# A change to a kernel

A Trainium2 kernel in Tile for eight cores. Each change is traced through the code before it is run; then its result is given, and at the end why.

## The inputs

From the reference program:

~~~python
kernel_name = 'mk_adj_preln_d1_adj_r2_899ddf'
_drawn_inputs = setup_float32
def setup_float32(seed: int=0):
    np.random.seed(seed)
    _w = jnp.asarray
    def _rec_inputs():
        import jax
        import jax.numpy as jnp
        _gk = jax.random.key(0)
        x = 7.22e-05 + 1 * jax.random.normal(jax.random.fold_in(_gk, 1), (4096, 512), jnp.float32)
        _a = jax.random.bernoulli(jax.random.fold_in(_gk, 2), 0.000976562, (4096, 4096))
        _af = _a.astype(jnp.float32)
        adj = _af
        return (x, adj)
    x, adj = _rec_inputs()
    def _L0_gnn_setup():
        import jax, jax.numpy as jnp
        import numpy as np
        N = 4096
        D = 512
        key = jax.random.key(0)
        ks = jax.random.split(key, 13)
        w_scale = 1.0 / np.sqrt(D)
        inp = {'query': jax.random.normal(ks[0], (N, D), dtype=jnp.float32), 'key': jax.random.normal(ks[1], (N, D), dtype=jnp.float32), 'value': jax.random.normal(ks[2], (N, D), dtype=jnp.float32), 'adj_matrix': jax.random.randint(ks[3], (N, N), 0, 2).astype(jnp.float32), 'Wq': jax.random.normal(ks[4], (D, D), dtype=jnp.float32) * w_scale, 'bq': jax.random.normal(ks[5], (D,), dtype=jnp.float32) * 0.01, 'Wk': jax.random.normal(ks[6], (D, D), dtype=jnp.float32) * w_scale, 'bk': jax.random.normal(ks[7], (D,), dtype=jnp.float32) * 0.01, 'Wv': jax.random.normal(ks[8], (D, D), dtype=jnp.float32) * w_scale, 'bv': jax.random.normal(ks[9], (D,), dtype=jnp.float32) * 0.01, 'Wm': jax.random.normal(ks[10], (D, D), dtype=jnp.float32) * w_scale, 'bm': jax.random.normal(ks[11], (D,), dtype=jnp.float32) * 0.01}
        return inp
    _L0_gnn_all = _L0_gnn_setup()
    _L0_gnn_in = {k: v for k, v in _L0_gnn_all.items() if k in ('key', 'value', 'Wq', 'bq', 'Wk', 'bk', 'Wv', 'bv', 'Wm', 'bm')}
    del _L0_gnn_all
    return {'x': x, 'adj': adj, 'L0_gnn_key': _L0_gnn_in['key'], 'L0_gnn_value': _L0_gnn_in['value'], 'L0_gnn_Wq': _L0_gnn_in['Wq'], 'L0_gnn_bq': _L0_gnn_in['bq'], 'L0_gnn_Wk': _L0_gnn_in['Wk'], 'L0_gnn_bk': _L0_gnn_in['bk'], 'L0_gnn_Wv': _L0_gnn_in['Wv'], 'L0_gnn_bv': _L0_gnn_in['bv'], 'L0_gnn_Wm': _L0_gnn_in['Wm'], 'L0_gnn_bm': _L0_gnn_in['bm']}
def setup_float32(seed=0):
    import zlib
    import numpy as np
    out = dict(_drawn_inputs(seed))
    spreads = {}
    factors = {'L0_gnn_bq': 45.838, 'L0_gnn_bk': 64.0, 'L0_gnn_bv': 6.794, 'L0_gnn_bm': 6.348}
    for name, (base, spread) in spreads.items():
        noise = np.random.default_rng([zlib.crc32(name.encode()), seed]).standard_normal(out[name].shape)
        drawn = base * np.exp(spread * noise) if base else spread * noise
        out[name] = jnp.asarray(drawn.astype(out[name].dtype))
    for name, factor in factors.items():
        out[name] = (out[name] * factor).astype(out[name].dtype)
    return out
def setup_inputs():
    return {k: jnp.asarray(v).astype(jnp.bfloat16) for k, v in setup_float32(0).items()}
~~~

## The kernel

This version passes the check below.

~~~python
import contextlib
import ml_dtypes
import numpy as np
import concourse.bass as bass
from concourse import mybir
CORES = ("core_a", "core_b", "hbm")
def input_shard_spec():
    return {
        "x": (CORES, None),
        "adj": (CORES, None),
        "L0_gnn_Wk": (None, CORES),
        "L0_gnn_Wv": (None, ("core_a", "core_b")),
        "L0_gnn_Wm": ("hbm", None),
    }
def kernel(tc, ins, outs):
    nc = tc.nc
    bf = mybir.dt.bfloat16
    f32 = mybir.dt.float32
    ALU = mybir.AluOpType
    ACT = mybir.ActivationFunctionType
    ENG = mybir.EngineType
    P = 128
    N, D = 4096, 512
    NB = 4
    DC = D // P
    W = 1024
    NJ = N // W
    MC = N // P
    H = 256
    E = D // 8
    GROUPS = [list(range(8))]
    DOWN, UP = 1e-9, 1e9
    QS = DOWN / 64.0
    TINY = 1e-5 * DOWN
    u16 = mybir.dt.uint16
    out = outs[0]
    x, adj = ins["x"], ins["adj"]
    key, value = ins["L0_gnn_key"], ins["L0_gnn_value"]
    Wq, bq = ins["L0_gnn_Wq"], ins["L0_gnn_bq"]
    Wk, bk = ins["L0_gnn_Wk"], ins["L0_gnn_bk"]
    Wv, bv = ins["L0_gnn_Wv"], ins["L0_gnn_bv"]
    Wm, bm = ins["L0_gnn_Wm"], ins["L0_gnn_bm"]
    eye = nc.inline_tensor(np.eye(P, dtype=ml_dtypes.bfloat16), name="eye")
    ALL = {ENG.PE, ENG.SP, ENG.Pool, ENG.DVE, ENG.Activation}
    with contextlib.ExitStack() as st:
        const = st.enter_context(tc.sbuf_pool(name="const", bufs=1))
        work = st.enter_context(tc.sbuf_pool(name="work", bufs=2))
        zpool = st.enter_context(tc.sbuf_pool(name="zpool", bufs=3))
        ps_s = st.enter_context(tc.psum_pool(name="ps_s", bufs=1))
        ps_u = st.enter_context(tc.psum_pool(name="ps_u", bufs=2))
        ps_m = st.enter_context(tc.psum_pool(name="ps_m", bufs=2))
        st.enter_context(tc.manual_schedule(engines=ALL))
        def ctile(shape, dt, name, tag=None):
            return const.tile(shape, dt, name=name, tag=tag or name)
        turn = [0]
        def two_banks(shape):
            turn[0] ^= 1
            return ps_s.tile(shape, f32, name=f"ps{turn[0]}")
        x_sb = ctile([P, NB, D], bf, "x_sb")
        xr = x[:, :].rearrange("(b p) d -> p b d", p=P)
        Wq_sb = ctile([P, DC, D], bf, "Wq_sb")
        Wk_sb = ctile([P, DC, E], bf, "Wk_sb")
        Wqr = Wq[:, :].rearrange("(c p) d -> p c d", p=P)
        bcol = [ctile([P, DC], bf, f"bcol{i}") for i in range(3)]
        bm_bc = ctile([P, D], bf, "bm_bc")
        ident = ctile([P, P], bf, "ident")
        partA = ctile([P, DC, E], bf, "partA")
        A = ctile([P, DC, 8, E], bf, "A")
        partb = ctile([P, 1], bf, "partb")
        colb = ctile([P, 8, 1], bf, "colb")
        warm = ctile([P, 512], bf, "warm")
        eps = ctile([P, 1], f32, "eps")
        def load_bias(i, t, eng=nc.gpsimd):
            with nc.allow_non_contiguous_dma(reason="bias columns"):
                eng.dma_start(out=bcol[i][:], in_=t[:].rearrange("(c p) -> p c", p=P))
        nc.sync.dma_start(out=x_sb[:, 0:2, :], in_=xr[:, 0:2, :])
        nc.scalar.dma_start(out=Wk_sb[:], in_=Wk[:, :].rearrange("(c p) d -> p c d", p=P))
        nc.sync.dma_start(out=Wq_sb[:, 0:2, :], in_=Wqr[:, 0:2, :])
        nc.sync.dma_start(out=Wq_sb[:, 2:4, :], in_=Wqr[:, 2:4, :])
        load_bias(0, bq, nc.sync)
        nc.sync.dma_start(out=x_sb[:, 2:4, :], in_=xr[:, 2:4, :])
        keyT = [ctile([P, DC, W], bf, f"keyT{j}") for j in range(NJ)]
        adj_sb = [ctile([P, N], bf, f"adj{b}") for b in range(NB)]
        def load_key(i):
            nc.sync.dma_start_transpose(out=keyT[i // 2][:, :, (i % 2) * 512:(i % 2 + 1) * 512],
                                        in_=key[i * 512:(i + 1) * 512, :])
        def load_adj(b, j, eng=nc.sync):
            js = slice(j * W, (j + 1) * W)
            eng.dma_start(out=adj_sb[b][:, js], in_=adj[b * P:(b + 1) * P, js])
        val = [ctile([P, 8, D], bf, f"val{j}") for j in range(4)]
        WmT = ctile([P, DC, H], bf, "WmT")
        Wv_sb = ctile([P, DC, P], bf, "Wv_sb")
        def load_val(j, eng=nc.sync):
            eng.dma_start(out=val[j][:], in_=value[j * W:(j + 1) * W, :].rearrange("(c p) d -> p c d", p=P))
        nc.vector.memset(warm[:], 0.0)
        nc.vector.memset(eps[:], 1e-5)
        def heat(n):
            for i in range(n):
                pw = ps_u.tile([P, 512], f32, name="pu")
                nc.tensor.matmul(pw[:], warm[:, 0:P], warm[:], start=True, stop=True)
        stats = ctile([P, NB, 6], f32, "stats")
        mv = ctile([P, NB, 2], f32, "mv")
        rstd = ctile([P, NB], f32, "rstd")
        nmr = ctile([P, NB], f32, "nmr")
        hT = ctile([P, DC, D], bf, "hT")
        def norm_stats(bs):
            n = slice(bs[0], bs[-1] + 1)
            for b in bs:
                nc.vector.bn_stats(out=stats[:, b, :], in_=x_sb[:, b, :])
            for b in bs:
                nc.vector.bn_aggr(out=mv[:, b, :], in_=stats[:, b, :])
            nc.scalar.activation(rstd[:, n], mv[:, n, 1], ACT.Sqrt, bias=eps[:])
        def norm_apply(bs):
            n = slice(bs[0], bs[-1] + 1)
            nc.vector.reciprocal(rstd[:, n], rstd[:, n])
            nc.vector.scalar_tensor_tensor(out=nmr[:, n], in0=mv[:, n, 0], scalar=-1.0, in1=rstd[:, n],
                                           op0=ALU.mult, op1=ALU.mult)
            hs = []
            for b in bs:
                h = work.tile([P, D], bf, name="h", bufs=4)
                nc.vector.tensor_scalar(h[:], x_sb[:, b, :], rstd[:, b:b + 1], nmr[:, b:b + 1], op0=ALU.mult, op1=ALU.add)
                hs.append(h)
            return hs
        def flip(b, h, dve):
            pt = ps_m.tile([P, D], bf, name="pt")
            for c in range(DC):
                nc.tensor.transpose(pt[:, c * P:(c + 1) * P], h[:, c * P:(c + 1) * P], ident[:])
            to, at = hT[:, :, b * P:(b + 1) * P], pt[:].rearrange("p (c n) -> p c n", c=DC)
            if dve:
                nc.vector.tensor_scalar(to, at, 0.0, None, op0=ALU.max)
            else:
                nc.scalar.activation(to, at, ACT.Relu)
        with tc.collective(replica_groups=GROUPS, shared_outs=[A[:], colb[:]], sems=2) as cc:
            nc.gpsimd.dma_start(out=ident[:], in_=eye[:, :])
            load_bias(1, bk)
            heat(8)
            norm_stats([0, 1])
            h01 = norm_apply([0, 1])
            pa = [two_banks([P, 2, D]) for _ in range(2)]
            for half in range(2):
                for d in range(DC):
                    for c in (2 * half, 2 * half + 1):
                        nc.tensor.matmul(pa[d // 2][:, d % 2, 0:E], Wq_sb[:, c, d * P:(d + 1) * P], Wk_sb[:, c, :],
                                         start=c == 0, stop=c == DC - 1)
                    if half == 1 and d % 2 == 1:
                        nc.scalar.copy(partA[:, d - 1:d + 1, :], pa[d // 2][:, :, 0:E])
            inc = cc.remote_dma_broadcast_einops(A[:], partA[:], remote_sem=cc.sems[0], repeat="R p c e -> S p c R e")
            pc = ps_m.tile([P, 12], f32, name="pt")
            for k in range(2):
                for c in range(DC):
                    nc.tensor.matmul(pc[k * E:(k + 1) * E, 0:1], Wk_sb[:, c, :], bcol[0][:, c:c + 1],
                                     start=c == 0, stop=c == DC - 1)
            nc.scalar.copy(partb[:], pc[:, 0:1])
            incb = cc.remote_dma_broadcast_einops(colb[:], partb[:], remote_sem=cc.sems[1], repeat="R p f -> S p R f")
            cc.wait_inc(cc.sems[0], inc, acquire=[A[:]])
            cc.wait_inc(cc.sems[1], incb, acquire=[colb[:]])
        load_adj(0, 0, nc.scalar)
        load_adj(1, 0, nc.scalar)
        bq_bc = ctile([P, DC, P], bf, "bq_bc")
        nc.gpsimd.tensor_copy(bq_bc[:], bcol[0][:, :].unsqueeze(2).to_broadcast([P, DC, P]))
        flip(0, h01[0], True)
        flip(1, h01[1], False)
        heat(2)
        norm_stats([2, 3])
        pc = ps_u.tile([P, 8], f32, name="pu")
        for d in range(DC):
            for c in range(DC):
                nc.tensor.matmul(pc[:, d:d + 1], Wq_sb[:, c, d * P:(d + 1) * P], bcol[1][:, c:c + 1], start=c == 0, stop=c == DC - 1)
        for c in range(DC):
            nc.tensor.matmul(pc[:, 4:5], bq_bc[:, c, :], bcol[1][:, c:c + 1], start=c == 0, stop=c == DC - 1)
        heat(3)
        wcol = ctile([P, DC], bf, "wcol")
        nc.vector.tensor_copy(wcol[:], pc[:, 0:4])
        bqk = ctile([P, DC + 1], f32, "bqk")
        nc.vector.tensor_scalar(bqk[:, DC:], pc[:, 4:5], QS, None, op0=ALU.mult)
        h23 = norm_apply([2, 3])
        for k in range(2):
            ks = slice(k * E, (k + 1) * E)
            nc.vector.tensor_scalar(bqk[ks, 0:DC], colb[ks, k::2, 0], QS, None, op0=ALU.mult)
        for j in range(NJ):
            load_key(2 * j)
            if j:
                load_adj(0, j)
            load_key(2 * j + 1)
            if j:
                load_adj(1, j)
            if j == 2:
                load_adj(2, 0)
        load_adj(2, 1)
        nc.sync.dma_start_transpose(out=WmT[:], in_=Wm[:, :])
        nc.sync.dma_start(out=Wv_sb[:], in_=Wv[:, :].rearrange("(c p) d -> p c d", p=P))
        nc.sync.dma_start(out=adj_sb[2][:, 2 * W:], in_=adj[2 * P:3 * P, 2 * W:])
        load_val(0)
        qkT = ctile([P, DC, D], bf, "qkT")
        cst = ctile([P, NB], f32, "cst")
        def query(h2):
            ns = slice(h2 * 2 * P, (h2 + 1) * 2 * P)
            pb = ps_m.tile([P, 2], f32, name="pt")
            for b in (0, 1):
                for c in range(DC):
                    nc.tensor.matmul(pb[:, b:b + 1], hT[:, c, ns.start + b * P:ns.start + (b + 1) * P], wcol[:, c:c + 1],
                                     start=c == 0, stop=c == DC - 1)
            nc.scalar.activation(cst[:, 2 * h2:2 * h2 + 2], pb[:], ACT.Identity, bias=bqk[:, DC:], scale=QS)
            pq = [(ps_m if d % 2 else ps_u).tile([P, 2 * P], f32, name="pt" if d % 2 else "pu") for d in range(DC)]
            for d in range(DC):
                for c in range(DC):
                    nc.tensor.matmul(pq[d][:], A[:, c, 2 * d:2 * d + 2, :].rearrange("p r e -> p (r e)"), hT[:, c, ns], start=c == 0, stop=c == DC - 1)
                if d % 2 == 0:
                    nc.vector.tensor_scalar(qkT[:, d, ns], pq[d][:], QS, bqk[:, d:d + 1], op0=ALU.mult, op1=ALU.add)
                else:
                    nc.scalar.activation(qkT[:, d, ns], pq[d][:], ACT.Identity, bias=bqk[:, d:d + 1], scale=QS)
        zb = [None] * NB
        mx = ctile([P, NB, NJ], f32, "mx")
        nm = ctile([P, NB], bf, "nm")
        sm = ctile([P, NB, NJ], f32, "sm")
        rinv = ctile([P, NB], f32, "rinv")
        def bank_half(ps, b, j, half):
            hs = slice(half * 512, (half + 1) * 512)
            for c in range(DC):
                nc.tensor.matmul(ps[:, hs], qkT[:, c, b * P:(b + 1) * P], keyT[j][:, c, hs],
                                 start=c == 0, stop=c == DC - 1)
        def scores(b, j, how=None):
            ps = two_banks([P, W])
            bank_half(ps, b, j, 0)
            bank_half(ps, b, j, 1)
            masks(b, j, ps, how)
        def masks(b, j, ps, how=None):
            if j == 0:
                zb[b] = zpool.tile([P, N], bf, name="zb") if b < 3 else ctile([P, N], bf, "z3", "keyT0")
            js = slice(j * W, (j + 1) * W)
            s = work.tile([P, W], bf, name="s", bufs=5)
            if how == "dve":
                nc.vector.scalar_tensor_tensor(out=s[:], in0=ps[:], scalar=cst[:, b:b + 1], in1=adj_sb[b][:, js],
                                               op0=ALU.add, op1=ALU.mult)
            else:
                nc.scalar.activation(s[:], ps[:], ACT.Identity, bias=cst[:, b:b + 1])
                eng = nc.gpsimd if how == "pool" else nc.vector
                eng.tensor_tensor(out=s[:], in0=s[:], in1=adj_sb[b][:, js], op=ALU.mult)
            pending.append((b, j, s))
            advance()
        pending = []
        halves = []
        def advance(lag=1):
            new = None
            if len(pending) > lag:
                b, j, t = pending.pop(0)
                m = work.tile([P, W], bf, name="m", bufs=3)
                nc.vector.tensor_scalar(m[:].bitcast(u16), t[:].bitcast(u16), 0x7FFF, None, op0=ALU.bitwise_and)
                new = (b, j, t, m)
            if halves:
                masked()
            if new:
                nc.vector.tensor_scalar(new[3][:], new[3][:], TINY, None, op0=ALU.is_lt)
                halves.append(new)
        def masked():
            b, j, t, m = halves.pop(0)
            js = slice(j * W, (j + 1) * W)
            nc.vector.tensor_tensor_reduce(out=zb[b][:, js], in0=t[:], in1=m[:], scale=UP,
                                           scalar=-3e38 if j == 0 else mx[:, b, j - 1:j],
                                           op0=ALU.subtract, op1=ALU.max, accum_out=mx[:, b, j:j + 1])
            if j == NJ - 1:
                nc.vector.tensor_scalar(nm[:, b:b + 1], mx[:, b, NJ - 1:NJ], -1.0, None, op0=ALU.mult)
        probs_T = [ctile([P, MC, P], bf, f"PT{i}") for i in range(NB)]
        def expo(b, j):
            js = slice(j * W, (j + 1) * W)
            nc.scalar.activation(zb[b][:, js], zb[b][:, js], ACT.Exp, bias=nm[:, b:b + 1], accum_out=sm[:, b, j:j + 1])
            nc.sync.dma_start_transpose(out=probs_T[b][:, j * 8:(j + 1) * 8, :], in_=zb[b][:, js])
        def norm_sum(b):
            nc.vector.reduce_sum(rinv[:, b:b + 1], sm[:, b, :], axis=mybir.AxisListType.X)
            nc.vector.reciprocal(rinv[:, b:b + 1], rinv[:, b:b + 1])
        query(0)
        flip(2, h23[0], True)
        flip(3, h23[1], False)
        query(1)
        spare = ctile([P, 1], f32, "spare")
        nc.scalar.activation(spare[:], eps[:], ACT.Exp)
        pair = [two_banks([P, W]) for _ in range(2)]
        for half in range(2):
            for b in range(2):
                bank_half(pair[b], b, 0, half)
        masks(0, 0, pair[0])
        masks(1, 0, pair[1], "pool")
        load_bias(2, bv)
        nc.gpsimd.dma_start(out=bm_bc[:], in_=bm[:].partition_broadcast(P))
        scores(0, 1, "pool")
        scores(1, 1, "pool")
        scores(0, 2, "pool")
        scores(1, 2, "pool")
        scores(2, 0, "pool")
        scores(2, 1, "pool")
        scores(0, 3)
        advance(0)
        scores(1, 3, "pool")
        advance(0)
        advance(0)
        share = ctile([P, H + 2], bf, "share")
        shares = ctile([P, 8, H + 2], bf, "shares", "adj0")
        pb = ps_m.tile([P, H], f32, name="pt")
        for c in range(DC):
            nc.tensor.matmul(pb[:], Wv_sb[:, c, :], WmT[:, c, :], start=c == 0, stop=c == DC - 1)
        nc.scalar.copy(share[:, 0:H], pb[:])
        pb = ps_m.tile([P, 2], f32, name="pt")
        for k in range(2):
            for c in range(DC):
                nc.tensor.matmul(pb[:, k:k + 1], WmT[:, c, k * P:(k + 1) * P], bcol[2][:, c:c + 1], start=c == 0, stop=c == DC - 1)
        nc.scalar.copy(share[:, H:], pb[:])
        with tc.collective(replica_groups=GROUPS, shared_outs=[shares[:]], sems=1) as cc:
            inc = cc.remote_dma_broadcast_einops(shares[:], share[:], remote_sem=cc.sems[0], repeat="R p f -> S p R f")
            cc.wait_inc(cc.sems[0], inc, acquire=[shares[:]])
        nc.gpsimd.dma_start(out=adj_sb[3][:], in_=adj[3 * P:4 * P, :])
        scores(2, 2, "pool")
        expo(0, 0)
        expo(0, 1)
        scores(2, 3, "dve")
        expo(0, 2)
        expo(0, 3)
        scores(3, 0, "pool")
        load_val(1)
        load_val(2)
        load_val(3)
        expo(1, 0)
        scores(3, 1, "dve")
        expo(1, 1)
        expo(1, 2)
        scores(3, 2, "pool")
        expo(1, 3)
        scores(3, 3, "dve")
        expo(2, 0)
        advance(0)
        advance(0)
        expo(2, 1)
        expo(2, 2)
        expo(2, 3)
        for j in range(NJ):
            expo(3, j)
        every = [ctile([P, 8, D], bf, f"every{b}", f"adj{b + 1}") for b in range(3)]
        last = ctile([P, 8, D], bf, "last", "keyT1")
        outr = out[:, :].rearrange("(r b p) f -> b p r f", r=8, p=P)
        outl = out[:, :].rearrange("(r b p) f -> b p r f", r=8, p=64)
        def attend_first(b):
            uT = work.tile([P, DC, P], bf, name="uT128")
            pu = [ps_u.tile([P, P], f32, name="pu") for _ in range(2)] + [ps_m.tile([P, P], f32, name="pt") for _ in range(2)]
            for m in range(MC):
                for i in range(DC):
                    nc.tensor.matmul(pu[i][:], val[m // 8][:, m % 8, i * P:(i + 1) * P], probs_T[b][:, m, :],
                                     start=m == 0, stop=m == MC - 1)
            for i in range(DC):
                nc.vector.tensor_copy(uT[:, i, :], pu[i][:])
            return uT
        def attend(b, n0, n, engines, after=()):
            uT = work.tile([P, DC, n], bf, name=f"uT{n}")
            for i in range(DC):
                pu = ps_u.tile([P, n], f32, name="pu")
                for m in range(MC):
                    nc.tensor.matmul(pu[:], val[m // 8][:, m % 8, i * P:(i + 1) * P], probs_T[b][:, m, n0:n0 + n],
                                     start=m == 0, stop=m == MC - 1)
                if engines[i] == "v":
                    nc.vector.tensor_copy(uT[:, i, :], pu[:])
                else:
                    nc.scalar.copy(uT[:, i, :], pu[:])
                if i < len(after) and after[i]:
                    after[i]()
            return uT
        def rows(b, p0, n, uT, n0):
            po = ps_m.tile([P, 2, H], f32, name="pt")[p0:p0 + n]
            for c in range(DC):
                nc.tensor.matmul(po, uT[:, c, n0:n0 + n], shares[:, 2 * c:2 * c + 2, 0:H], start=c == 0, stop=c == DC - 1)
            mine = work.tile([P, D], bf, name="mine")[p0:p0 + n]
            nc.vector.scalar_tensor_tensor(out=mine, in0=po.rearrange("p a f -> p (a f)"), scalar=rinv[p0:p0 + n, b:b + 1],
                                           in1=xb[p0:p0 + n, b, :], op0=ALU.mult, op1=ALU.add)
            return mine
        xb = ctile([P, NB, D], bf, "xb", "A")
        brow = ctile([P, D], f32, "brow", "Wq_sb")
        col_bc = ctile([P, 2, 2, P], bf, "col_bc", "bq_bc")
        nc.gpsimd.tensor_copy(col_bc[:], shares[:, 0:2, H:].unsqueeze(3).to_broadcast([P, 2, 2, P]))
        uT0 = attend_first(0)
        pb = ps_m.tile([P, D], f32, name="pt")
        for k in range(4):
            nc.tensor.matmul(pb[:, k * P:(k + 1) * P], col_bc[:, k // 2, k % 2, :], ident[:], start=True, stop=True)
        nc.vector.tensor_tensor(out=brow[:], in0=pb[:], in1=bm_bc[:], op=ALU.add)
        for b in range(NB):
            nc.gpsimd.tensor_tensor(out=xb[:, b, :], in0=x_sb[:, b, :], in1=brow[:], op=ALU.add)
        for b in range(NB):
            norm_sum(b)
        m0 = []
        uT1 = attend(1, 0, P, "ssss", (lambda: m0.append(rows(0, 0, P, uT0, 0)),))
        m0 = m0[0]
        with tc.collective(replica_groups=GROUPS, shared_outs=[e[:] for e in every + [last]], sems=5) as cc:
            def send(k, dst, mine):
                inc = cc.remote_dma_broadcast_einops(dst, mine, remote_sem=cc.sems[k], repeat="R p f -> S p R f")
                cc.wait_inc(cc.sems[k], inc, acquire=[dst])
            def out_block(b, m):
                send(b, every[b][:], m)
                nc.sync.dma_start(out=outr[b], in_=every[b][:])
            def out_rows(b, uT):
                out_block(b, rows(b, 0, P, uT, 0))
            def out_half(i, uT):
                m = rows(3, i * 64, 64, uT, 0)
                send(3 + i, last[i * 64:i * 64 + 64], m)
                nc.sync.dma_start(out=outl[6 + i], in_=last[i * 64:i * 64 + 64])
            out_block(0, m0)
            out_rows(1, uT1)
            uT2 = attend(2, 0, P, "ssss")
            uT3 = attend(3, 0, 64, "ssss", (lambda: out_rows(2, uT2),))
            uT4 = attend(3, 64, 64, "ssss", (lambda: out_half(0, uT3),))
            out_half(1, uT4)
~~~

## The check

Each version is built for the chip and then run in the instruction-level simulator with its race detector on. The run must end, and the outputs must be finite and agree with the reference within bounds. A version can fail by a data race, a semaphore race, a deadlock, NaN or inf, wrong values, a read of memory that it has not written, or a refusal by the build. The simulator fills memory that was never written with NaN and refuses most reads of bytes that still belong to an earlier tile. Tile gives a tile its slot at its first write; tiles of one tag take their slots in the order in which the code first writes them, while other ready work may be reordered; a deadlock over slots is found when the kernel is built. The race detector takes semaphore waits and drains, with what follows from them, as order. Queue order serves between TensorE's matmuls and transposes, except in the row-tile case below; on another engine it does not order a compute instruction's write after an earlier compute instruction's read, whatever the distance. It also counts as data races, when nothing orders them, two engines on one PSUM bank and 32-partition quadrant, reads included; two matmuls from different row tiles of one tiling mode into one bank and quadrant; and two Pool instructions in which different Q7 cores both read or both write the same 16 partitions, the cores being counted from each operand's start partition. A wait on an engine's compute instruction covers its earlier compute instructions. Most reads of SBUF or PSUM bytes last written under another tensor's name are refused, padding included.

## Change 1, to the kernel above

~~~diff
--- before.py
+++ after.py
@@ -103,6 +103,7 @@
         rstd = ctile([P, NB], f32, "rstd")
         nmr = ctile([P, NB], f32, "nmr")
         hT = ctile([P, DC, D], bf, "hT")
+        hn = ctile([P, NB, 2 * (H + 2)], bf, "hn")
         def norm_stats(bs):
             n = slice(bs[0], bs[-1] + 1)
             for b in bs:
@@ -115,17 +116,13 @@
             nc.vector.reciprocal(rstd[:, n], rstd[:, n])
             nc.vector.scalar_tensor_tensor(out=nmr[:, n], in0=mv[:, n, 0], scalar=-1.0, in1=rstd[:, n],
                                            op0=ALU.mult, op1=ALU.mult)
-            hs = []
             for b in bs:
-                h = work.tile([P, D], bf, name="h", bufs=4)
-                nc.vector.tensor_scalar(h[:], x_sb[:, b, :], rstd[:, b:b + 1], nmr[:, b:b + 1], op0=ALU.mult, op1=ALU.add)
-                hs.append(h)
-            return hs
-        def flip(b, h, dve):
-            pt = ps_m.tile([P, D], bf, name="pt")
+                nc.vector.tensor_scalar(hn[:, b, 0:D], x_sb[:, b, :], rstd[:, b:b + 1], nmr[:, b:b + 1],
+                                        op0=ALU.mult, op1=ALU.add)
+        def flip(b, dve, pt):
             for c in range(DC):
-                nc.tensor.transpose(pt[:, c * P:(c + 1) * P], h[:, c * P:(c + 1) * P], ident[:])
-            to, at = hT[:, :, b * P:(b + 1) * P], pt[:].rearrange("p (c n) -> p c n", c=DC)
+                nc.tensor.transpose(pt[:, c * P:(c + 1) * P], hn[:, b, c * P:(c + 1) * P], ident[:])
+            to, at = hT[:, :, b * P:(b + 1) * P], pt.rearrange("p (c n) -> p c n", c=DC)
             if dve:
                 nc.vector.tensor_scalar(to, at, 0.0, None, op0=ALU.max)
             else:
@@ -135,7 +132,7 @@
             load_bias(1, bk)
             heat(8)
             norm_stats([0, 1])
-            h01 = norm_apply([0, 1])
+            norm_apply([0, 1])
             pa = [two_banks([P, 2, D]) for _ in range(2)]
             for half in range(2):
                 for d in range(DC):
@@ -158,9 +155,9 @@
         load_adj(1, 0, nc.scalar)
         bq_bc = ctile([P, DC, P], bf, "bq_bc")
         nc.gpsimd.tensor_copy(bq_bc[:], bcol[0][:, :].unsqueeze(2).to_broadcast([P, DC, P]))
-        flip(0, h01[0], True)
-        flip(1, h01[1], False)
-        heat(2)
+        flip(0, True, ps_m.tile([P, D], bf, name="pt")[:])
+        flip(1, False, ps_m.tile([P, D], bf, name="pt")[:])
+        heat(6)
         norm_stats([2, 3])
         pc = ps_u.tile([P, 8], f32, name="pu")
         for d in range(DC):
@@ -168,47 +165,57 @@
                 nc.tensor.matmul(pc[:, d:d + 1], Wq_sb[:, c, d * P:(d + 1) * P], bcol[1][:, c:c + 1], start=c == 0, stop=c == DC - 1)
         for c in range(DC):
             nc.tensor.matmul(pc[:, 4:5], bq_bc[:, c, :], bcol[1][:, c:c + 1], start=c == 0, stop=c == DC - 1)
-        heat(3)
         wcol = ctile([P, DC], bf, "wcol")
         nc.vector.tensor_copy(wcol[:], pc[:, 0:4])
         bqk = ctile([P, DC + 1], f32, "bqk")
         nc.vector.tensor_scalar(bqk[:, DC:], pc[:, 4:5], QS, None, op0=ALU.mult)
-        h23 = norm_apply([2, 3])
+        norm_apply([2, 3])
         for k in range(2):
             ks = slice(k * E, (k + 1) * E)
             nc.vector.tensor_scalar(bqk[ks, 0:DC], colb[ks, k::2, 0], QS, None, op0=ALU.mult)
-        for j in range(NJ):
-            load_key(2 * j)
-            if j:
-                load_adj(0, j)
-            load_key(2 * j + 1)
-            if j:
-                load_adj(1, j)
-            if j == 2:
-                load_adj(2, 0)
-        load_adj(2, 1)
+        def load_adj_half(b, half, eng=nc.sync):
+            hs = slice(half * 2 * W, (half + 1) * 2 * W)
+            eng.dma_start(out=adj_sb[b][:, hs], in_=adj[b * P:(b + 1) * P, hs])
+        for i in range(4):
+            load_key(i)
+        load_adj(0, 1)
+        load_adj(1, 1)
+        load_key(4)
+        load_adj(2, 0)
+        load_key(5)
+        load_adj(0, 2)
+        load_adj(1, 2)
         nc.sync.dma_start_transpose(out=WmT[:], in_=Wm[:, :])
         nc.sync.dma_start(out=Wv_sb[:], in_=Wv[:, :].rearrange("(c p) d -> p c d", p=P))
-        nc.sync.dma_start(out=adj_sb[2][:, 2 * W:], in_=adj[2 * P:3 * P, 2 * W:])
+        load_key(6)
+        load_adj(2, 1)
+        load_key(7)
+        load_adj(0, 3)
+        load_adj(1, 3)
+        load_adj_half(2, 1)
+        load_adj_half(3, 0)
         load_val(0)
         qkT = ctile([P, DC, D], bf, "qkT")
         cst = ctile([P, NB], f32, "cst")
-        def query(h2):
+        def query(h2, between=None):
             ns = slice(h2 * 2 * P, (h2 + 1) * 2 * P)
-            pb = ps_m.tile([P, 2], f32, name="pt")
+            pq = [(ps_m if d % 2 else ps_u).tile([P, 2 * P], f32, name="pt" if d % 2 else "pu") for d in range(DC)]
+            for d in range(DC):
+                for c in range(DC):
+                    nc.tensor.matmul(pq[d][:], A[:, c, 2 * d:2 * d + 2, :].rearrange("p r e -> p (r e)"), hT[:, c, ns],
+                                     start=c == 0, stop=c == DC - 1)
+                if d % 2 == 0:
+                    nc.vector.tensor_scalar(qkT[:, d, ns], pq[d][:], QS, bqk[:, d:d + 1], op0=ALU.mult, op1=ALU.add)
+                else:
+                    nc.scalar.activation(qkT[:, d, ns], pq[d][:], ACT.Identity, bias=bqk[:, d:d + 1], scale=QS)
+                if d == 1 and between:
+                    between()
+            pb = ps_u.tile([P, 2], f32, name="pu")
             for b in (0, 1):
                 for c in range(DC):
                     nc.tensor.matmul(pb[:, b:b + 1], hT[:, c, ns.start + b * P:ns.start + (b + 1) * P], wcol[:, c:c + 1],
                                      start=c == 0, stop=c == DC - 1)
             nc.scalar.activation(cst[:, 2 * h2:2 * h2 + 2], pb[:], ACT.Identity, bias=bqk[:, DC:], scale=QS)
-            pq = [(ps_m if d % 2 else ps_u).tile([P, 2 * P], f32, name="pt" if d % 2 else "pu") for d in range(DC)]
-            for d in range(DC):
-                for c in range(DC):
-                    nc.tensor.matmul(pq[d][:], A[:, c, 2 * d:2 * d + 2, :].rearrange("p r e -> p (r e)"), hT[:, c, ns], start=c == 0, stop=c == DC - 1)
-                if d % 2 == 0:
-                    nc.vector.tensor_scalar(qkT[:, d, ns], pq[d][:], QS, bqk[:, d:d + 1], op0=ALU.mult, op1=ALU.add)
-                else:
-                    nc.scalar.activation(qkT[:, d, ns], pq[d][:], ACT.Identity, bias=bqk[:, d:d + 1], scale=QS)
         zb = [None] * NB
         mx = ctile([P, NB, NJ], f32, "mx")
         nm = ctile([P, NB], bf, "nm")
@@ -219,12 +226,12 @@
             for c in range(DC):
                 nc.tensor.matmul(ps[:, hs], qkT[:, c, b * P:(b + 1) * P], keyT[j][:, c, hs],
                                  start=c == 0, stop=c == DC - 1)
-        def scores(b, j, how=None):
+        def scores(b, j, how=None, later=False):
             ps = two_banks([P, W])
             bank_half(ps, b, j, 0)
             bank_half(ps, b, j, 1)
-            masks(b, j, ps, how)
-        def masks(b, j, ps, how=None):
+            return masks(b, j, ps, how, later)
+        def masks(b, j, ps, how=None, later=False):
             if j == 0:
                 zb[b] = zpool.tile([P, N], bf, name="zb") if b < 3 else ctile([P, N], bf, "z3", "keyT0")
             js = slice(j * W, (j + 1) * W)
@@ -236,6 +243,8 @@
                 nc.scalar.activation(s[:], ps[:], ACT.Identity, bias=cst[:, b:b + 1])
                 eng = nc.gpsimd if how == "pool" else nc.vector
                 eng.tensor_tensor(out=s[:], in0=s[:], in1=adj_sb[b][:, js], op=ALU.mult)
+            if later:
+                return b, j, s
             pending.append((b, j, s))
             advance()
         pending = []
@@ -268,33 +277,26 @@
         def norm_sum(b):
             nc.vector.reduce_sum(rinv[:, b:b + 1], sm[:, b, :], axis=mybir.AxisListType.X)
             nc.vector.reciprocal(rinv[:, b:b + 1], rinv[:, b:b + 1])
-        query(0)
-        flip(2, h23[0], True)
-        flip(3, h23[1], False)
+        def flips():
+            pt = ps_s.tile([P, 2, 2 * D], bf, name="ps1")
+            flip(2, True, pt[:, 0, 0:D])
+            flip(3, False, pt[:, 1, 0:D])
+        query(0, flips)
         query(1)
         spare = ctile([P, 1], f32, "spare")
         nc.scalar.activation(spare[:], eps[:], ACT.Exp)
-        pair = [two_banks([P, W]) for _ in range(2)]
-        for half in range(2):
-            for b in range(2):
-                bank_half(pair[b], b, 0, half)
-        masks(0, 0, pair[0])
-        masks(1, 0, pair[1], "pool")
+        scores(0, 0)
+        scores(1, 0, "pool")
         load_bias(2, bv)
         nc.gpsimd.dma_start(out=bm_bc[:], in_=bm[:].partition_broadcast(P))
-        scores(0, 1, "pool")
+        scores(0, 1)
         scores(1, 1, "pool")
-        scores(0, 2, "pool")
+        scores(2, 0, "pool")
+        scores(0, 2)
         scores(1, 2, "pool")
-        scores(2, 0, "pool")
-        scores(2, 1, "pool")
-        scores(0, 3)
-        advance(0)
-        scores(1, 3, "pool")
-        advance(0)
-        advance(0)
+        piece = scores(2, 1, "pool", later=True)
         share = ctile([P, H + 2], bf, "share")
-        shares = ctile([P, 8, H + 2], bf, "shares", "adj0")
+        shares = ctile([P, 8, H + 2], bf, "shares", "hn")
         pb = ps_m.tile([P, H], f32, name="pt")
         for c in range(DC):
             nc.tensor.matmul(pb[:], Wv_sb[:, c, :], WmT[:, c, :], start=c == 0, stop=c == DC - 1)
@@ -307,46 +309,59 @@
         with tc.collective(replica_groups=GROUPS, shared_outs=[shares[:]], sems=1) as cc:
             inc = cc.remote_dma_broadcast_einops(shares[:], share[:], remote_sem=cc.sems[0], repeat="R p f -> S p R f")
             cc.wait_inc(cc.sems[0], inc, acquire=[shares[:]])
-        nc.gpsimd.dma_start(out=adj_sb[3][:], in_=adj[3 * P:4 * P, :])
+        scores(0, 3)
+        advance(0)
+        scores(1, 3, "pool")
+        advance(0)
+        pending.append(piece)
+        expo(0, 0)
         scores(2, 2, "pool")
-        expo(0, 0)
         expo(0, 1)
-        scores(2, 3, "dve")
+        scores(2, 3, "pool")
+        load_val(1)
         expo(0, 2)
+        scores(3, 0, "pool")
         expo(0, 3)
-        scores(3, 0, "pool")
-        load_val(1)
+        load_adj_half(3, 1)
         load_val(2)
-        load_val(3)
         expo(1, 0)
         scores(3, 1, "dve")
         expo(1, 1)
+        load_val(3)
         expo(1, 2)
+        def attend_part(b, pu, m0, m1):
+            for m in range(m0, m1):
+                for i in range(DC):
+                    nc.tensor.matmul(pu[i], val[m // 8][:, m % 8, i * P:(i + 1) * P], probs_T[b][:, m, :],
+                                     start=m == 0, stop=m == MC - 1)
+        def attend_end(pu):
+            uT = work.tile([P, DC, P], bf, name="uT128")
+            for i in range(DC):
+                nc.vector.tensor_copy(uT[:, i, :], pu[i])
+            return uT
+        pu0 = [ps_u.tile([P, P], f32, name="pu")[:] for _ in range(2)] + [ps_m.tile([P, P], f32, name="pt")[:] for _ in range(2)]
+        attend_part(0, pu0, 0, 16)
         scores(3, 2, "pool")
         expo(1, 3)
         scores(3, 3, "dve")
         expo(2, 0)
         advance(0)
+        expo(2, 1)
         advance(0)
-        expo(2, 1)
         expo(2, 2)
         expo(2, 3)
         for j in range(NJ):
             expo(3, j)
+        attend_part(0, pu0, 16, 24)
+        pu1 = [two_banks([P, 2, D]) for _ in range(2)]
+        pu1 = [pu1[i // 2][:, i % 2, 0:P] for i in range(DC)]
+        attend_part(1, pu1, 0, 16)
+        attend_part(0, pu0, 24, 32)
+        uT0 = attend_end(pu0)
         every = [ctile([P, 8, D], bf, f"every{b}", f"adj{b + 1}") for b in range(3)]
         last = ctile([P, 8, D], bf, "last", "keyT1")
         outr = out[:, :].rearrange("(r b p) f -> b p r f", r=8, p=P)
         outl = out[:, :].rearrange("(r b p) f -> b p r f", r=8, p=64)
-        def attend_first(b):
-            uT = work.tile([P, DC, P], bf, name="uT128")
-            pu = [ps_u.tile([P, P], f32, name="pu") for _ in range(2)] + [ps_m.tile([P, P], f32, name="pt") for _ in range(2)]
-            for m in range(MC):
-                for i in range(DC):
-                    nc.tensor.matmul(pu[i][:], val[m // 8][:, m % 8, i * P:(i + 1) * P], probs_T[b][:, m, :],
-                                     start=m == 0, stop=m == MC - 1)
-            for i in range(DC):
-                nc.vector.tensor_copy(uT[:, i, :], pu[i][:])
-            return uT
         def attend(b, n0, n, engines, after=()):
             uT = work.tile([P, DC, n], bf, name=f"uT{n}")
             for i in range(DC):
@@ -373,7 +388,6 @@
         brow = ctile([P, D], f32, "brow", "Wq_sb")
         col_bc = ctile([P, 2, 2, P], bf, "col_bc", "bq_bc")
         nc.gpsimd.tensor_copy(col_bc[:], shares[:, 0:2, H:].unsqueeze(3).to_broadcast([P, 2, 2, P]))
-        uT0 = attend_first(0)
         pb = ps_m.tile([P, D], f32, name="pt")
         for k in range(4):
             nc.tensor.matmul(pb[:, k * P:(k + 1) * P], col_bc[:, k // 2, k % 2, :], ident[:], start=True, stop=True)
@@ -382,9 +396,10 @@
             nc.gpsimd.tensor_tensor(out=xb[:, b, :], in0=x_sb[:, b, :], in1=brow[:], op=ALU.add)
         for b in range(NB):
             norm_sum(b)
-        m0 = []
-        uT1 = attend(1, 0, P, "ssss", (lambda: m0.append(rows(0, 0, P, uT0, 0)),))
-        m0 = m0[0]
+        attend_part(1, pu1, 16, 24)
+        m0 = rows(0, 0, P, uT0, 0)
+        attend_part(1, pu1, 24, 32)
+        uT1 = attend_end(pu1)
         with tc.collective(replica_groups=GROUPS, shared_outs=[e[:] for e in every + [last]], sems=5) as cc:
             def send(k, dst, mine):
                 inc = cc.remote_dma_broadcast_einops(dst, mine, remote_sem=cc.sems[k], repeat="R p f -> S p R f")
@@ -399,8 +414,7 @@
                 send(3 + i, last[i * 64:i * 64 + 64], m)
                 nc.sync.dma_start(out=outl[6 + i], in_=last[i * 64:i * 64 + 64])
             out_block(0, m0)
-            out_rows(1, uT1)
-            uT2 = attend(2, 0, P, "ssss")
+            uT2 = attend(2, 0, P, "ssss", (lambda: out_rows(1, uT1),))
             uT3 = attend(3, 0, 64, "ssss", (lambda: out_rows(2, uT2),))
             uT4 = attend(3, 64, 64, "ssss", (lambda: out_half(0, uT3),))
             out_half(1, uT4)
~~~

### Trace

1. The hunks, in order.
 - New const tile `hn` `[P, 4, 516]` bf16; `norm_apply` writes `hn[:, b, 0:D]` and returns nothing. The `h` tiles go.
 - `flip` takes a PSUM view `pt`. Flips 0 and 1 use `ps_m`; `heat(2)` becomes `heat(6)`, and `heat(3)` goes.
 - Loads on sync are reordered; `load_adj_half` is new, and `adj_sb[3]` is loaded in halves on sync.
 - `query` runs the `pq` groups first, calls `between` after d=1, then forms `pb` in `ps_u`.
 - `scores`/`masks` gain `later`; flips 2 and 3 share one `ps1` tile; the pair of j=0 scores becomes plain scores.
 - `shares` moves from tag `adj0` to tag `hn`; its collective comes before `scores(0, 3)`.
 - `attend_first` is split into `attend_part`/`attend_end`; `pu0` holds all of `ps_u` and `ps_m`, `pu1` holds `ps_s`.
 - The tail: rows 0 inside block 1's attention; `out_rows(1, uT1)` becomes an `after` of attend(2).

2. Space. Does `hn` fit? Per partition: key, adj, val and probs 4 x 32768 = 131072; `x_sb`, `Wq_sb`, `A`, `hT`, `qkT` 20480; `hn` 4128; `bm_bc`, `warm`, `bq_bc`, `Wv_sb` 4096; `WmT` 2048; `Wk_sb`, `partA` 1024; `ident` 256; `bcol` 96; `share` 544; `stats`, `mx`, `sm` 224; twelve tiles of 32, 384. That is 164352. Work: s 10240, m 6144, uT128 2048, uT64 1024, mine 2048, in all 21504. `zpool` 24576. The total is 210432. The Trainium skill's SBUF page gives about 208 KiB usable, so about 2,400 remain. The four `h` slots (4096) went and 4128 came, a growth of 32 bytes.

3. `hn` and `shares` in one slot. 4 x 516 = 2064 = 8 x 258, equal sizes. Are any bytes of `hn` read unwritten? `flip` reads `hn[:, b, c * P:(c + 1) * P]`, at most column 511, all written by `norm_apply`. Are bytes of `shares` read that still carry the old name? The broadcast `"R p f -> S p R f"` fills all eight R with 258 columns each, and rows and `col_bc` read only those. The last reads of `hn` are the transposes of `flip(3, ...)` in `query(0, flips)`, well before the collective, and nothing writes `hn` afterwards. The collective declares `shared_outs=[shares[:]]`, so the slot hand-over is its to signal. No later `hn` user can wait on `shares`.

4. `flips` in PSUM. `[P, 2, 2 * D]` bf16 is 4096 bytes, two banks; `pt[:, 0, 0:D]` lies in the first and `pt[:, 1, 0:D]` in the second. Vector reads the first while TensorE and then ScalarE use the second: no shared bank. The PSUM page lets a transpose write bf16, in aligned pairs at unit step, and lets Vector and Scalar read bf16. Tag `ps1` had `pa[0]` (first toggle gives 1), evacuated by `nc.scalar.copy(partA...)`; `turn` is back at 0 after two calls, so `scores(0, 0)` takes `ps1` next, after both relus. Both writes go to `hT` columns 256 to 511, while query(0) reads 0 to 255. Query(1) follows them.

5. `query` slots. `pu`: `pc`, `pq[0]`, `pq[2]`, `pb`, with two slots. `pb` takes that of `pq[0]`, read by Vector before. `pt`: flips 0 and 1, `pq[1]`, `pq[3]`, each released by an earlier evacuation. The two columns of `pb` are successive finished groups, so the second start clears only bits. `cst` is written before any `masks` reads it. The extra heats rotate `pu` and nobody reads them.

6. Loads. Keys 0 to 7 all appear. adj0 and adj1: quarter 0 on scalar, quarters 1 to 3 on sync. adj2: quarters 0, 1 and the upper half. adj3: lower half early, upper half after `expo(0, 3)`. `scores(3, 1)` needs columns to 2047, in the lower half; `scores(3, 2)` comes after the upper load in the code. `WmT` and `Wv_sb` precede the share matmuls. Val 0 to 3 each load once, and `attend_part(0, pu0, 0, 16)` needs val 0 and 1, both issued before. All transposes stay on sync, a single stream.

7. Does the held `piece` break the mask order or the five `s` slots? Number the scores s1 to s16.
 - s1 (0,0): nothing. s2 (1,0): pop s1. s3 (0,1): pop s2, mask s1. s4 (1,1), s5 (2,0): masks s2, s3.
 - s6 (0,2): pop s5, mask s4. s7 (1,2): pop s6, mask s5; pending s7.
 - s8 (2,1), held; its slot, s3's, is free.
 - s9 (0,3): pop s7, mask s6; `advance(0)`: pop s9, mask s7.
 - s10 (1,3): no pop, mask s9; this writes `nm` 0. `advance(0)`: pop s10. Then s8 is appended.
 - s11 (2,2): pop s8, mask s10, `nm` 1. s12 (2,3): pop s11, mask s8. s13 (3,0): mask s11.
 - s14 (3,1): pop s13, mask s12, `nm` 2. s15: mask s13. s16: pop s15, mask s14.
 - First late `advance(0)`: pop s16, mask s15; second: mask s16, `nm` 3.
 For b=2 the order is s5, s8, s11, s12, so each `mx[:, b, j - 1:j]` exists. At most five `s` are live, and each slot's former mask precedes its reuse in the code.

8. Does each `expo` come after its `nm`? `expo(0, 0)` follows the mask of s9; `expo(1, 0)` that of s10; `expo(2, 0)` that of s12; `expo(3, j)` that of s16. `z3` under `keyT0` is first written by the mask of s13, in `scores(3, 1)`, after the last read of key 0 in `scores(3, 0)`.

9. The early collective. Could a wait close a ring? It needs `share`: `Wv_sb`, `WmT`, and `bcol[2]`, whose Pool load sits before `scores(0, 1)`. No send depends on later work. Pool's multiply of s8 is before it, and s10's after it; Vector waits for s10 only after sends that need neither. All key transposes are ahead in the code and all `expo` transposes after it, as required for the hazard in the Trainium skill's hang page; the Tile layer serialises transposes against remote sends.

10. `pu0` over four banks. It takes both `pu` and both `pt` slots, after the share tiles were copied. Until `attend_end(pu0)` every intervening PSUM tile is `ps_s`: `scores(3, 2)`, `scores(3, 3)`, `pu1`. No `pt` or `pu` is requested, so no slot ring. Ranges 0-16, 16-24, 24-32 cover m once, with start only at 0 and stop at 31. Could another start clear an open group? Each of the eight views lies in its own bank (`pu1[i // 2][:, i % 2, 0:P]`), so no. TensorE waits on `expo(0, 1)` before `scores(3, 2)`, which depends on none of it.

11. `pu1` stays open in `ps_s` while `brow`'s `pb` and `rows(0, ...)` use `ps_m`, freed by Vector's copies of `pu0`. `rinv`, `xb` and `shares` are set before `rows`. `pu1` ranges also cover 0 to 31.

12. The tail. `uT128` has two slots: uT0, uT1, then attend(2), which reuses uT0's slot after the matmuls of `rows(0, ...)`. The `after` at i=0 reads uT1, still held. `mine`: m0 is sent before the third is needed. `every0` under adj1 and `every2` under adj3 follow the last masks of those tiles. `send` uses semaphores 0, 1, 2, 3, 4 once each.

13. Weighing. No fault was met. The riskiest new access is the remote write to `shares` in the slot of `hn`, closed by the equal 2064 elements, by `flip(3, False, pt[:, 1, 0:D])` as the last read well before, and by `shared_outs=[shares[:]]`. Second is the long hold of `pu0`, closed by the absence of any `ps_u` or `ps_m` tile before `attend_end(pu0)`. The forecast is that the version passes.

Verdict before the run: it passes the check (chance of passing: 88 in 100).

### Result

The version passed the check.

## Why change 1 passed

A near version read memory that it had not written, or went out of bounds:

~~~text
concourse.bass_interp.WorkerFailure: Worker process crashed during simulation: 3 (exit code 1), 8 (exit code 1)
Worker 3 raised RuntimeError: Attempt to read data for sbuf tensor mx_307 (id: 45) accessed memory that's uninitialized
(The other workers' errors are in this exception's `raised`, and on stderr.)
~~~

From that version to this one:

~~~diff
--- before.py
+++ after.py
@@ -314,7 +314,7 @@
         scores(1, 3, "pool")
         advance(0)
+        pending.append(piece)
         expo(0, 0)
         scores(2, 2, "pool")
-        pending.append(piece)
         expo(0, 1)
         scores(2, 3, "pool")
~~~

The place most easily broken is block 2's running maximum, whose piece (2, 1) is now formed early by `piece = scores(2, 1, "pool", later=True)` and queued later. `masked()` reads `mx[:, b, j - 1:j]` when j > 0, so the pieces of one block must be masked in rising j. The queue is first in, first out, so the place of `pending.append(piece)` decides that.

Here the append comes while `pending` is empty, just before `scores(2, 2, "pool")`. That call appends (2, 2) and pops (2, 1). `scores(2, 3, "pool")` then masks (2, 1), writing `mx[:, 2, 1:2]`, and `scores(3, 0, "pool")` masks (2, 2), which reads it.

In the near version `scores(2, 2, "pool")` runs first, so the queue becomes (2, 2), (2, 1). `scores(2, 3, "pool")` pops (2, 2), and `scores(3, 0, "pool")` masks it before (2, 1). It reads `mx[:, 2, 1:2]`, which nothing has written. The message names `mx_307` and "uninitialized"; the moved append is the only difference. The message gives no index, but run through the queue the near version has no other read of `mx` that comes before its write. The rule comes from the code and the message.

The trace in hindsight. The forecast was right. Step 7 decided it: it orders block 2 as s5, s8, s11, s12 and says each `mx[:, b, j - 1:j]` exists. The near run confirms how much that order matters, though step 13 ranked the `shares` write riskiest instead.

Step 8 is false in "first written by the mask of s13, in `scores(3, 1)`". `scores(3, 1)` is s14 and masks s12; s13 is masked in s15, `scores(3, 2)`. That is later still, so the `keyT0` conclusion stands.

Step 9 rests on Tile serialising transposes against remote sends. The pass shows no fault in the `hn` slot hand-over, the `ps1` flips or the long hold of `pu0` in the simulator; it settles nothing about the chip.

To carry over. When a change holds back one piece of a chained running maximum, run the queue by hand and check that each piece's predecessor is masked, and so has written its accumulator column, before the piece that reads it.
